# A change to a kernel

A Trainium2 kernel in raw Bass. Each change is traced through the code before it is run; then its result is given, and at the end why.

## The inputs

From the reference program:

~~~python
kernel_name = 'mk_conv_seq_d2_conv_nchw256_r2_a0c261'
~~~

The reference program's inputs, by name, type and shape:

~~~text
x: float32 [8, 128, 64, 64]
L0_conv_sa_wq: float32 [128, 128]
L0_conv_sa_wk: float32 [128, 128]
L0_conv_sa_wv: float32 [128, 128]
L0_conv_sa_wf: float32 [128, 128]
L0_conv_sa_bf: float32 [128]
L0_conv_ca_wq: float32 [128, 128]
L0_conv_ca_wk: float32 [128, 128]
L0_conv_ca_wv: float32 [128, 128]
L0_conv_ca_wf: float32 [128, 128]
L0_conv_ca_bf: float32 [128]
L0_conv_ln_self_g: float32 [128]
L0_conv_ln_self_b: float32 [128]
L0_conv_ln_cross_g: float32 [128]
L0_conv_ln_cross_b: float32 [128]
L0_conv_ffn_w1: float32 [128, 512]
L0_conv_ffn_b1: float32 [512]
L0_conv_ffn_w2: float32 [512, 128]
L0_conv_ffn_b2: float32 [128]
L0_conv_ln_out_g: float32 [128]
L0_conv_ln_out_b: float32 [128]
L1_conv_weight: float32 [128, 128, 3, 3]
L1_conv_gamma: float32 [128]
L1_conv_beta: float32 [128]
~~~

## The kernel

This version passes the check below. Parts that the changes do not touch are left out, as marked.

~~~python
from contextlib import ExitStack
from collections import namedtuple
import concourse.bass as bass
from concourse import mybir
ALU = mybir.AluOpType
ACT = mybir.ActivationFunctionType
AX = mybir.AxisListType
F32 = mybir.dt.float32
F16 = mybir.dt.float16
BF16 = mybir.dt.bfloat16
IMAGES, C, H, W = 8, 128, 64, 64
WIN = 8
TOK = WIN * WIN
HEADS = 8
DH = C // HEADS
STRIPS = H // WIN
SW = WIN * W
PAIRS = SW // (2 * TOK)
DOWN = 4
LH = H // DOWN
LT = LH * LH
LPAIRS = LT // (2 * TOK)
STRIDE = WIN // DOWN
KP = LH - STRIDE + WIN
DF = 512
FB = DF // C
VC = 96
MAP = W + 2
TAPS = 9
EPS = 1e-5
QS = DH ** -0.5
CHUNK = 1024
CHUNKS = H * W // CHUNK
PER = STRIPS // 2
Unit = namedtuple("Unit", "kind half par no pairs body crosses image i")
def attention_conv(nc, x, wq, wk, wv, wf, bias_rows, gains, shifts, b1, w1, w2, convw, bn, consts, out):
    with ExitStack() as ctx:
        def sb(name, shape, dt=F32):
            return ctx.enter_context(nc.sbuf_tensor(name, shape, dt))
        def bank(name):
            return ctx.enter_context(nc.psum_tensor(name, [128, 512], F32))
        def sem(name):
            return ctx.enter_context(nc.semaphore(name))
        self_out = nc.dram_tensor("self_out", (IMAGES * STRIPS, C, SW), F32, kind="Internal").ap()
        ffn_out = nc.dram_tensor("ffn_out", (IMAGES, C, H * W), F32, kind="Internal").ap()
# ... lines 46 to 54 left out
        headmask = sb("headmask", [128, 4])
# ... lines 56 to 64 left out
        xself = sb("xself", [128, 2, SW])
# ... lines 66 to 68 left out
        qc_hi = sb("qc_hi", [128, 8 * TOK], F16)
        qc_lo = sb("qc_lo", [128, 8 * TOK], F16)
        qm_hi = sb("qm_hi", [128, 2, 8, 4, TOK], F16)
        qm_lo = sb("qm_lo", [128, 2, 8, 4, TOK], F16)
# ... lines 73 to 94 left out
        smap = sb("smap", [128, MAP, MAP], BF16)
        yconv = sb("yconv", [128, IMAGES * H * W], F16)
        ystats = sb("ystats", [128, IMAGES * STRIPS, 6])
# ... lines 98 to 100 left out
        ps_proj, ps_hid, ps_max, ps_o, ps_t, ps_y = (
            bank(n) for n in ("ps_proj", "ps_hid", "ps_max", "ps_o", "ps_t", "ps_y"))
# ... lines 103 to 105 left out
        s_xself_in = [sem("s_xself_in0"), sem("s_xself_in1")]
# ... lines 107 to 116 left out
        s_rstd2 = sem("s_rstd2")
        s_q = sem("s_q")
        s_k = sem("s_k")
        s_v = sem("s_v")
        s_proj_free = sem("s_proj_free")
        s_qhi = sem("s_qhi")
        s_qm = sem("s_qm")
        s_khi = sem("s_khi")
        s_ot = sem("s_ot")
        s_oT = sem("s_oT")
        s_y = sem("s_y")
        s_stats = sem("s_stats")
        s_mv = sem("s_mv")
# ... lines 130 to 144 left out
        s_relu = sem("s_relu")
# ... lines 146 to 152 left out
        s_sign = sem("s_sign")
# ... lines 154 to 159 left out
        s_conv = sem("s_conv")
        s_yconv = sem("s_yconv")
        s_ystats = sem("s_ystats")
# ... lines 163 to 166 left out
        s_sum = sem("s_sum")
        def pair_at(units, n):
            for u in units:
                if u is None or n < u.pairs:
                    return None if u is None else (u, n)
                n -= u.pairs
        def head(do, u):
            do("gather", u)
            for stage in ("queries", "keys", "values"):
                do(stage, u)
            do("rough", u, 0)
            do("scores", u, 0)
            do("rough", u, 1)
        ends_mixed = {
            "cross": ({0: ((), ("turn",), ("project",)), 1: (("apply",), (), ("spread",)),
                       2: ((), ("hidden0",), ("hidden1",)), 3: ((), ("hidden2",), ("hidden3",))},
                      {0: ((), ("hidden4",), ()), 1: (("apply2",), (), ("out",))}),
            "self": ({2: ((), ("turn",), ("project",)), 3: (("apply",), (), ("spread",))},
                     {0: ((), (), ("pool",))})}
        ends_narrow = {
            "cross": ({0: ((), ("turn",), ("project",)), 1: (("apply",), (), ("spread",)), 2: ((), ("hidden0",), ()),
                       3: ((), ("hidden1", "hidden2"), ("hidden3", "hidden4"))},
                      {0: (("apply2",), ("out",), ())}),
            "self": ({0: ((), ("turn",), ("project",)), 1: (("apply",), (), ("spread",)), 2: ((), ("pool",), ())},
                     {})}
        def run_unit(do, u, older, before, after, narrow):
            starts = {1: ("queries", "keys"), 2: ("values",)} if narrow else {
                0: ("queries",), 1: ("keys",), 2: ("values",)}
            tables = ends_narrow if narrow else ends_mixed
            def ends(k, place):
                for unit_of, distance in ((older, 1), (before, 0)):
                    if unit_of is not None:
                        for stage in tables[unit_of.kind][distance].get(k, ((), (), ()))[place]:
                            do(stage, unit_of)
            for k in range(u.pairs):
                nxt = pair_at((u, after), k + 1)
                over = pair_at((u, after), k + 2)
                if nxt:
                    do("scores", *nxt)
                if over:
                    do("rough", *over)
                ends(k, 0)
                if after and k == 0:
                    do("gather", after)
                if after:
                    for stage in starts.get(k, ()):
                        do(stage, after)
                ends(k, 1)
                do("weigh", u, k)
                ends(k, 2)
        def unit(kind, half, par, no, body, crosses, image, i):
            return Unit(kind, half, par, no, LPAIRS if kind == "low" else PAIRS, body, crosses, image, i)
        def strips_of_image(do, fori, units_at):
            def body(i):
                units = units_at(i)
                earlier = units_at(i - 1)[-2:] if not (type(i) is int and i == 0) else [None, None]
                later = units_at(i + 1)[0] if not (type(i) is int and i == PER - 1) else None
                row = earlier + units + [later]
                for n in range(2, len(row) - 1):
                    run_unit(do, row[n], row[n - 2], row[n - 1], row[n + 1], len(units) == 2)
            head(do, units_at(0)[0])
            body(0)
            with fori(0, PER - 2) as i:
                body(i + 1)
            body(PER - 1)
            return units_at(PER - 1)[-2:]
        def finish(do, older, last, low, image):
            strips = list(range(STRIPS)) if image is not None else []
            def some_conv(count):
                for _ in range(min(count, len(strips))):
                    do("conv", image, strips.pop(0))
            if older.kind == "cross":
                if last.kind == "self":
                    do("hidden4", older)
                do("apply2", older)
                do("out", older)
            do("turn", last)
            do("project", last)
            if last.kind == "cross":
                do("apply", last)
                do("spread", last)
                for b in range(FB + 1):
                    do(f"hidden{b}", last)
                do("apply2", last)
                do("out", last)
                some_conv(STRIPS)
                return
            some_conv(1)
            do("apply", last)
            do("spread", last)
            do("pool", last)
            some_conv(1)
            do("make_low", low)
            do("queries", low)
            some_conv(1)
            do("keys", low)
            do("values", low)
            do("rough", low, 0)
            some_conv(1)
            do("scores", low, 0)
            do("rough", low, 1)
            do("scores", low, 1)
            do("weigh", low, 0)
            do("weigh", low, 1)
            some_conv(1)
            do("turn", low)
            do("project", low)
            some_conv(1)
            do("apply", low)
            do("spread", low)
            some_conv(STRIPS)
            do("pad_low", low)
        def walk(fori, do):
            per_image = 2 * STRIPS + 1
            older, last = strips_of_image(do, fori, lambda i: [
                unit("self", h, h, i * 2 + h, i, 0, 0, i) for h in range(2)])
            finish(do, older, last, unit("low", 0, 0, STRIPS, 0, 0, 0, 0), None)
            with fori(0, IMAGES - 1) as n:
                def pairs_of_units(i):
                    no = n * per_image + (i * 4 + (STRIPS + 1))
                    bc = n * PER + i
                    return [unit("cross" if u % 2 == 0 else "self", u // 2, u % 2, no + u,
                                 bc if u % 2 == 0 else bc + PER, bc * 2 + (u + 1) // 2, n, i) for u in range(4)]
                older, last = strips_of_image(do, fori, pairs_of_units)
                finish(do, older, last,
                       unit("low", 0, 0, n * per_image + (3 * STRIPS + 1), n + 1, n * STRIPS + STRIPS, n, 0), n)
            older, last = strips_of_image(do, fori, lambda i: [
                unit("cross", h, h, i * 2 + (h + STRIPS + 1 + (IMAGES - 1) * per_image), i + (IMAGES - 1) * PER,
                     (i + (IMAGES - 1) * PER) * 2 + h, IMAGES - 1, i) for h in range(2)])
            finish(do, older, last, None, IMAGES - 1)
        def telling(stages):
            return lambda stage, *what: stages[stage](*what) if stage in stages else None
        def loads_after(u):
            if u.kind == "low" or (type(u.no) is int and u.no < 2):
                return None
            narrow = type(u.image) is int
            return u.no - 1 if narrow else u.no - 3
        def step(u):
            return PAIRS // u.pairs
        def pair_no(u, k):
            return u.no * PAIRS + k * step(u)
        def query_source(u):
            return xlow[:, :] if u.kind == "low" else (xself if u.kind == "self" else xcross)[:, u.half, :]
        def key_source(u):
            return xpatch[:, u.half, :] if u.kind == "cross" else query_source(u)
        def which(u):
            return 1 if u.kind == "cross" else 0
# ... lines 314 to 326 left out
        def _(sp):
            for to, src in setup_loads:
                sp.dma_start(to, src).then_inc(s_setup, 16)
            sp.wait_ge(s_prep_v, 2)
            for r in range(PAIRS):
                for part, src in ((0, brow_hi), (1, brow_lo)):
                    sp.dma_start(brow[part:part + 1, :, r, :],
                                 src[:, :].rearrange("p (a c) -> p a c", a=3)).then_inc(s_brow, 16)
            def load_tokens(u):
                strip = bass.ds(u.body * 2 + u.half, 1)
                if loads_after(u) is not None:
                    sp.wait_ge(s_y, loads_after(u))
                if u.kind == "self":
                    sp.dma_start(xself[:, u.half, :], x[strip, :, :].rearrange("a c t -> (a c) t")
                                 ).then_inc(s_xself_in[u.half], 16)
                if u.kind == "cross":
                    sp.wait_ge(s_self_stored[u.half], u.body * 16 + 16)
                    sp.dma_start(xcross[:, u.half, :], self_out[strip, :, :].rearrange("a c t -> (a c) t")
                                 ).then_inc(s_xcross[u.half], 16)
            walk(nc.sync.Fori, telling({"queries": load_tokens}))
            for h in range(2):
                sp.wait_ge(s_x2_stored[h], 16 * IMAGES * PER)
            def chunk(dram, image, q):
                return dram[bass.ds(image, 1), :, q * CHUNK:(q + 1) * CHUNK].rearrange("a c t -> (a c) t")
            def load(image, q):
                sp.wait_ge(s_last_out[q], image * 16)
                sp.dma_start(lastx[:, q, :], chunk(ffn_out, image, q)).then_inc(s_last_in[q], 16)
            def store(image, q):
                sp.wait_ge(s_sum, image * CHUNKS + q + 1)
                sp.dma_start(chunk(out, image, q), lastx[:, q, :]).then_inc(s_last_out[q], 16)
# ... lines 357 to 366 left out
            for q in range(CHUNKS):
                sp.wait_ge(s_last_out[q], 16 * IMAGES)
        @block.tensor
        def _(pe):
            mm = nc.tensor.matmul
            def project(u, kind):
                w = (wq_sb if kind == "q" else wk_sb)[:, which(u), :]
                src = (query_source(u) if kind == "q" else key_source(u)).rearrange(
                    "c (p w t) -> c p w t", w=2, t=TOK)
                n = u.pairs * TOK
                for g in range(2):
                    for win in range(2):
                        last = mm(ps_proj[64 * win:64 * win + 64, g * n:(g + 1) * n], w[:, 64 * g:64 * g + 64],
                                  src[:, :, win, :], start=True, stop=True, skip_group_check=True)
                last.then_inc(s_q if kind == "q" else s_k, 1)
            def project_q(u):
                if u.kind == "self":
                    pe.wait_ge(s_xself_in[u.half], u.body * 16 + 16)
                elif u.kind == "cross":
                    pe.wait_ge(s_xcross[u.half], u.body * 16 + 16)
                else:
                    pe.wait_ge(s_xlow, u.body + 1)
                pe.wait_ge(s_proj_free, u.no * 3)
                project(u, "q")
            def project_k(u):
                if u.kind == "cross":
                    pe.wait_ge(s_xpatch, u.body * 2 + (u.half + 1))
                pe.wait_ge(s_proj_free, u.no * 3 + 1)
                project(u, "k")
            def project_v(u):
                pe.wait_ge(s_proj_free, u.no * 3 + 2)
                src = key_source(u)
                for p in range(u.pairs):
                    last = mm(ps_proj[:, C * p:C * p + C], src[:, C * p:C * p + C], wv_sb[:, which(u), :],
                              start=True, stop=True, skip_group_check=True)
                last.then_inc(s_v, 1)
            def rough_scores(u, k):
                if k == 0:
                    pe.wait_ge(s_qm, u.no + 1)
                    pe.wait_ge(s_khi, u.no + 1)
                for j in range(4):
                    a = (j // 2) * u.pairs + k
                    last = mm(ps_max[:, 128 * j:128 * j + 128],
                              qm_hi[:, u.par, a, 2 * (j % 2):2 * (j % 2) + 2, :].rearrange("p h t -> p (h t)"),
                              ks_hi[:, u.par, a, :, :].rearrange("p w t -> p (w t)"),
                              start=True, stop=True, skip_group_check=True)
                last.then_inc(s_max, step(u))
            def scores(u, k):
                ps = ps_s[k % 2]
                if k == 0:
                    pe.wait_ge(s_proj_free, u.no * 3 + 2)
                for g in range(2):
                    a = g * u.pairs + k
                    for n, (kk, qq) in enumerate(((ks_hi, qm_hi), (ks_hi, qm_lo), (ks_lo, qm_hi))):
                        mm(ps[:, 256 * g:256 * g + 256], kk[:, u.par, a, :, :].rearrange("p w t -> p (w t)"),
                           qq[:, u.par, a, :, :].rearrange("p h t -> p (h t)"),
                           start=(g == 0 and n == 0), stop=False, skip_group_check=True)
                pe.wait_ge(s_negb, pair_no(u, k) + step(u))
                for j in range(4):
                    last = mm(ps[:, 128 * j:128 * j + 128],
                              negmax_b[:, k % 2, 2 * j:2 * j + 2, :].rearrange("p w t -> p (w t)"),
                              identb[:, :], start=False, stop=True, skip_group_check=True)
                last.then_inc(s_s, step(u))
            def weigh(u, k):
                if k == 0:
                    pe.wait_ge(s_proj_free, u.no * 3 + 3)
                pe.wait_ge(s_prob, pair_no(u, k) + step(u))
                pe.wait_ge(s_on, pair_no(u, k))
                for j in range(4):
                    last = mm(ps_o[:, VC * j:VC * j + VC], prob[:, k % 2, 128 * j:128 * j + 128],
                              vb[:, u.par, 4 * k + j, :], start=True, stop=True, skip_group_check=True)
                last.then_inc(s_pv, step(u))
            def turn_heads(u):
                pe.wait_ge(s_on, u.no * PAIRS + PAIRS)
                pe.wait_ge(s_xt_out, u.no)
                pe.wait_ge(s_sign, u.crosses)
                for p in range(u.pairs):
                    last = mm(ps_t[:, C * p:C * p + C], onorm[:, u.par, p, :], ident[:, :], is_transpose=True,
                              start=True, stop=True, skip_group_check=True)
                last.then_inc(s_ot, 1)
                residual(u, query_source(u), which(u))
            def residual(u, src, bias):
                for p in range(u.pairs):
                    mm(ps_y[:, C * p:C * p + C], src[:, C * p:C * p + C], ident[:, :], is_transpose=True,
                       start=(p == 0), stop=False, skip_group_check=True)
                mm(ps_y[:, 0:C * u.pairs], ones2[:, :],
                   brow[:, bias, 0:u.pairs, :].rearrange("p a c -> p (a c)"), start=False, stop=False,
                   skip_group_check=True)
            def project_out(u):
                pe.wait_ge(s_oT, u.no + 1)
                for p in range(u.pairs):
                    last = mm(ps_y[:, C * p:C * p + C], oT[:, C * p:C * p + C], wf_sb[:, which(u), :],
                              start=False, stop=True, skip_group_check=True)
                last.then_inc(s_y, 1)
            def turn_tokens(pairs, done):
                for p in range(pairs):
                    last = mm(ps_t[:, C * p:C * p + C], xn[:, C * p:C * p + C], ident[:, :], is_transpose=True,
                              start=True, stop=True, skip_group_check=True)
                last.then_inc(done, 1)
            def spread(u):
                pe.wait_ge(s_xn, u.no + 1)
                turn_tokens(u.pairs, s_xt)
            def hidden(u, b):
                if b == 0:
                    pe.wait_ge(s_xt_out, u.no + 1)
                    pe.wait_ge(s_yconv, u.image * STRIPS)
                pe.wait_ge(s_relu, u.crosses * FB + b)
                if b < FB:
                    mm(ps_hid[:, :], w1_sb[:, C * b:C * b + C], xf[:, :], start=True, stop=True,
                       skip_group_check=True).then_inc(s_hid, 1)
                if b == 0:
                    residual(u, xf, 2)
                else:
                    for p in range(PAIRS):
                        last = mm(ps_y[:, C * p:C * p + C], hid[:, b - 1, C * p:C * p + C], w2_sb[:, b - 1, :],
                                  start=False, stop=(b == FB), skip_group_check=True)
                if b == FB:
                    last.then_inc(s_y2, 1)
            def turn_out(u):
                pe.wait_ge(s_xn2, u.crosses + 1)
                turn_tokens(PAIRS, s_xt2)
            def conv(image, s):
                if s == 0:
                    pe.wait_ge(s_sign, image * STRIPS + STRIPS)
                    pe.wait_ge(s_relu, image * STRIPS * FB + STRIPS * FB)
                else:
                    pe.wait_ge(s_yconv, image * STRIPS + s)
                for t in range(TAPS):
                    dy, dx = t // 3, t % 3
                    last = mm(ps_hid[:, :].rearrange("p (r w) -> p r w", r=WIN), convs[:, t, :],
                              smap[:, WIN * s + dy:WIN * s + dy + WIN, dx:dx + W],
                              start=(t == 0), stop=(t == TAPS - 1), skip_group_check=True)
                last.then_inc(s_conv, 1)
            pe.wait_ge(s_setup, 16 * len(setup_loads))
            pe.wait_ge(s_brow, 16 * 2 * PAIRS)
            pe.wait_ge(s_prep_v, 3)
            pe.wait_ge(s_prep_a, 1)
# ... lines 504 to 510 left out
                "out": turn_out, "conv": conv}))
        @block.scalar
        def _(act):
            activation = nc.scalar.activation
            def take_q(u):
                act.wait_ge(s_q, u.no + 1)
                n = 2 * u.pairs * TOK
                activation(qc_hi[:, 0:n], ps_proj[:, 0:n], ACT.Identity, scale=QS).then_inc(s_qhi, 1)
            def take_k(u):
                act.wait_ge(s_k, u.no + 1)
                a = 2 * u.pairs
                for win in range(2):
                    r = slice(64 * win, 64 * win + 64)
                    last = activation(ks_hi[r, u.par, 0:a, win, :],
                                      ps_proj[r, 0:a * TOK].rearrange("p (a t) -> p a t", a=a), ACT.Identity)
                last.then_inc(s_khi, 1)
            def take_v(u):
                act.wait_ge(s_v, u.no + 1)
                a = 4 * u.pairs
                for win in range(2):
                    r = slice(64 * win, 64 * win + 64)
                    last = activation(vb[r, u.par, 0:a, 32 * win:32 * win + 32],
                                      ps_proj[r, 0:a * 32].rearrange("p (a t) -> p a t", a=a), ACT.Identity)
                last.then_inc(s_proj_free, 1)
            def exponentials(u, k):
                act.wait_ge(s_s, pair_no(u, k) + step(u))
                activation(prob[:, k % 2, :], ps_s[k % 2][:, :], ACT.Exp).then_inc(s_prob, step(u))
            def take_turned(u):
                act.wait_ge(s_ot, u.no + 1)
                n = u.pairs * C
                src = ps_t[:, 0:n].rearrange("p (a h t) -> p a h t", h=2, t=TOK)
                to = oT[:, 0:n].rearrange("p (a w t) -> p a w t", w=2, t=TOK)
                for win in range(2):
                    for h2 in range(2):
                        last = activation(to[64 * h2:64 * h2 + 64, :, win, :], src[64 * win:64 * win + 64, :, h2, :],
                                          ACT.Identity)
                last.then_inc(s_oT, 1)
            def take_output(u):
                act.wait_ge(s_xt, u.no + 1)
                if u.kind == "self":
                    act.wait_ge(s_self_stored[u.half], u.body * 16)
                    act.wait_ge(s_colsum, u.body * 2 + u.half)
                    to = xa[:, u.half, :]
                elif u.kind == "cross":
                    to = xf[:, :]
                else:
                    act.wait_ge(s_kv0, u.body)
                    to = low_out[:, :]
                m = which(u)
                activation(to, ps_t[:, 0:u.pairs * C], ACT.Identity, bias=shift[:, m:m + 1],
                           scale=gain[:, m:m + 1]).then_inc(s_xt_out, 1)
            def store_self(u):
                act.wait_ge(s_xt_out, u.no + 1)
                act.dma_start(self_out[bass.ds(u.body * 2 + u.half, 1), :, :].rearrange("a c t -> (a c) t"),
                              xa[:, u.half, :]).then_inc(s_self_stored[u.half], 16)
            def take_hidden(u, b):
                act.wait_ge(s_hid, u.crosses * FB + b + 1)
                activation(hid[:, b, :], ps_hid[:, :], ACT.Relu, bias=b1_sb[:, b:b + 1]).then_inc(s_relu, 1)
            def take_out(u):
                act.wait_ge(s_xt2, u.crosses + 1)
                act.wait_ge(s_x2_stored[u.half], u.body * 16)
                src = ps_t[:, :].rearrange("p (v r w) -> p v r w", v=WIN, r=WIN)
                activation(x2[:, u.half, :].rearrange("p (r v w) -> p v r w", r=WIN, v=WIN), src, ACT.Identity,
                           bias=shift[:, 2:3], scale=gain[:, 2:3]).then_inc(s_x2, 1)
                act.wait_ge(s_conv, u.image * STRIPS)
                rows = smap[:, bass.ds(u.i * 2 * WIN + (u.half * WIN + 1), WIN), 1:1 + W]
                activation(rows.rearrange("p r (v w) -> p v r w", v=WIN), src, ACT.Sign,
                           bias=shift[:, 2:3], scale=gain[:, 2:3]).then_inc(s_sign, 1)
                act.wait_ge(s_x2, u.crosses + 1)
                act.dma_start(ffn_out[bass.ds(u.image, 1), :, bass.ds(u.i * 2 * SW + u.half * SW, SW)
                                      ].rearrange("a c t -> (a c) t"),
                              x2[:, u.half, :]).then_inc(s_x2_stored[u.half], 16)
            def take_conv(image, s):
                act.wait_ge(s_conv, image * STRIPS + s + 1)
                activation(yconv[:, bass.ds(image * H * W + s * SW, SW)], ps_hid[:, :], ACT.Identity
                           ).then_inc(s_yconv, 1)
            act.wait_ge(s_setup, 16 * len(setup_loads))
            activation(convs[:, :, :].rearrange("p a b -> p (a b)"),
                       hid[:, 0:3, :].rearrange("p a b -> p (a b)")[:, 0:TAPS * C], ACT.Sign).then_inc(s_prep_a, 1)
            act.wait_ge(s_prep_v, 3)
            act.wait_ge(s_prep_g, 2)
            act.wait_ge(s_prep_a, 1)
            walk(nc.scalar.Fori, telling({
                "queries": take_q, "keys": take_k, "values": take_v, "scores": exponentials, "turn": take_turned,
# ... lines 595 to 597 left out
                "conv": take_conv}))
            act.wait_ge(s_bnab, 3)
            with nc.scalar.Fori(0, IMAGES) as i:
                for q in range(CHUNKS):
                    act.wait_ge(s_sum, i * CHUNKS + (q - 1) if q else i * CHUNKS)
                    activation(lasty[:, q % 2, :], yconv[:, bass.ds(i * H * W + q * CHUNK, CHUNK)], ACT.Identity,
                               bias=bnv[:, 6:7], scale=bnv[:, 4:5]).then_inc(s_affine, 1)
        @block.vector
        def _(dve):
            v = nc.vector
            def split_q(u):
                dve.wait_ge(s_qhi, u.no + 1)
                a = 2 * u.pairs
                v.scalar_tensor_tensor(out=qc_lo[:, 0:a * TOK], in0=ps_proj[:, 0:a * TOK], scalar=QS,
                                       in1=qc_hi[:, 0:a * TOK], op0=ALU.mult, op1=ALU.subtract
                                       ).then_inc(s_proj_free, 1)
                dve.wait_ge(s_proj_free, u.no * 3 + 1)
                for src, to in ((qc_hi, qm_hi), (qc_lo, qm_lo)):
                    for h in range(4):
                        last = v.tensor_scalar(to[:, u.par, 0:a, h, :],
                                               src[:, 0:a * TOK].rearrange("p (a t) -> p a t", a=a),
                                               headmask[:, h:h + 1], None, ALU.mult)
                last.then_inc(s_qm, 1)
            def split_k(u):
                dve.wait_ge(s_khi, u.no + 1)
                a = 2 * u.pairs
                for win in range(2):
                    r = slice(64 * win, 64 * win + 64)
                    last = v.tensor_tensor(ks_lo[r, u.par, 0:a, win, :],
                                           ps_proj[r, 0:a * TOK].rearrange("p (a t) -> p a t", a=a),
                                           ks_hi[r, u.par, 0:a, win, :], ALU.subtract)
                last.then_inc(s_proj_free, 1)
            def maxima(u, k):
                dve.wait_ge(s_max, pair_no(u, k) + step(u))
                v.tensor_reduce(negmax[:, k % 2, :], ps_max[:, :].rearrange("p (a t) -> p a t", t=TOK), AX.X,
                                ALU.max, negate=True).then_inc(s_neg, step(u))
                dve.wait_ge(s_neg, pair_no(u, k) + step(u))
                v.tensor_copy(negmax_b[:, k % 2, :, :],
                              negmax[:, k % 2, :].unsqueeze(2).to_broadcast([128, 8, TOK])
                              ).then_inc(s_negb, step(u))
            def normalise(u, k):
                dve.wait_ge(s_pv, pair_no(u, k) + step(u))
                blocks = ps_o[:, 0:4 * VC].rearrange("p (j c) -> p j c", j=4)
                v.reciprocal(rden[:, k % 2, :, :], blocks[:, :, 64:66]).then_inc(s_rden, step(u))
                dve.wait_ge(s_rden, pair_no(u, k) + step(u))
                for h2 in range(2):
                    r = slice(64 * h2, 64 * h2 + 64)
                    last = v.tensor_tensor(
                        onorm[r, u.par, k, :].rearrange("p (w j d) -> p j w d", w=2, j=4),
                        blocks[r, :, 0:64].rearrange("p j (w h d) -> p j w h d", w=2, h=2)[:, :, :, h2, :],
                        rden[r, k % 2, :, :].unsqueeze(3).to_broadcast([64, 4, 2, DH]), ALU.mult)
                last.then_inc(s_on, step(u))
            def norm_stats(pairs, count, done, stats_done, mv_done):
                dve.wait_ge(done, count)
                for p in range(pairs):
                    last = v.bn_stats(stats[:, p, :], ps_y[:, C * p:C * p + C])
                last.then_inc(stats_done, 1)
                dve.wait_ge(stats_done, count)
                dve.sem_inc(s_aggr, 1)
                for p in range(pairs):
                    last = v.bn_aggr(mv[:, p, :], stats[:, p, :])
                last.then_inc(mv_done, 1)
            def norm_apply(pairs, count, rstd_done, done):
                dve.wait_ge(rstd_done, count)
                for p in range(pairs):
                    last = v.tensor_scalar(xn[:, C * p:C * p + C], ps_y[:, C * p:C * p + C], mv[:, p, 0:1],
                                           rstd[:, p:p + 1], ALU.subtract, ALU.mult)
                last.then_inc(done, 1)
            def stats1(u):
                norm_stats(u.pairs, u.no + 1, s_y, s_stats, s_mv)
            def apply1(u):
                norm_apply(u.pairs, u.no + 1, s_rstd, s_xn)
            def stats2(u):
                norm_stats(PAIRS, u.crosses + 1, s_y2, s_stats2, s_mv2)
            def apply2(u):
                norm_apply(PAIRS, u.crosses + 1, s_rstd2, s_xn2)
            def pool(u):
                strip = u.body * 2 + u.half
                dve.wait_ge(s_xt_out, u.no + 1)
                dve.wait_ge(s_pooled, strip)
                v.tensor_reduce(colsum[:, :], xa[:, u.half, :].rearrange("p (a f) -> p a f", f=DOWN), AX.X,
                                ALU.add).then_inc(s_colsum, 1)
                dve.wait_ge(s_colsum, strip + 1)
                v.tensor_reduce(low_sum[:, bass.ds(u.i * 2 + u.half, 1), :].rearrange("p a (w c) -> p (a w) c", c=2),
                                colsum[:, :].rearrange("p (w r c) -> p w c r", r=DOWN, c=2), AX.X,
                                ALU.add).then_inc(s_pooled, 1)
            def make_low(low):
                dve.wait_ge(s_pooled, low.body * STRIPS + STRIPS)
                q = LH // WIN
                for wi in range(q):
                    last = v.tensor_scalar(
                        xlow[:, :].rearrange("p (a b s t) -> p a b s t", a=q, b=q, s=4)[:, wi, :, :, :],
                        low_sum[:, 4 * wi:4 * wi + 4, :].rearrange("p s (b t) -> p b s t", b=q),
                        1.0 / (DOWN * DOWN), None, ALU.mult)
                last.then_inc(s_xlow, 1)
            def pad_low(low):
                dve.wait_ge(s_xt_out, low.no + 1)
                dve.wait_ge(s_xpatch, low.body * STRIPS)
                q = LH // WIN
                for wi in range(q):
# ... lines 698 to 703 left out
                                src[:, q * wi + wj, :, :, r, :])
                last.then_inc(s_kv0, 1)
                dve.wait_ge(s_kv0, low.body + 1)
                v.tensor_copy(kvpad[:, 0:LH, LH:KP], kvpad[:, 0:LH, 0:KP - LH]).then_inc(s_kv1, 1)
                dve.wait_ge(s_kv1, low.body + 1)
                v.tensor_copy(kvpad[:, LH:KP, :], kvpad[:, 0:KP - LH, :]).then_inc(s_kv, 1)
            def conv_stats(image, s):
                dve.wait_ge(s_yconv, image * STRIPS + s + 1)
                v.bn_stats(ystats[:, bass.ds(image * STRIPS + s, 1), :].rearrange("p a b -> p (a b)"),
                           yconv[:, bass.ds(image * H * W + s * SW, SW)]).then_inc(s_ystats, 1)
            dve.wait_ge(s_setup, 16 * len(setup_loads))
            v.tensor_copy(brow_hi[:, :], brow_f[:, :]).then_inc(s_prep_v, 1)
            dve.wait_ge(s_prep_v, 1)
            v.tensor_tensor(brow_lo[:, :], brow_f[:, :], brow_hi[:, :], ALU.subtract).then_inc(s_prep_v, 1)
            v.tensor_copy(ones2[:, :], ones2_f[:, :])
            v.tensor_copy(identb[:, :], ident[:, :])
# ... lines 720 to 723 left out
            walk(nc.vector.Fori, telling({
                "queries": split_q, "keys": split_k, "rough": maxima, "weigh": normalise, "project": stats1,
                "apply": apply1, "hidden4": stats2, "apply2": apply2, "pool": pool, "make_low": make_low,
                "pad_low": pad_low, "conv": conv_stats}))
            dve.wait_ge(s_ystats, IMAGES * STRIPS)
            v.bn_aggr(bnv[:, 0:2], ystats[:, :, :].rearrange("p a b -> p (a b)")).then_inc(s_bn, 1)
            dve.wait_ge(s_bnr, 2)
            v.tensor_tensor(bnv[:, 4:5], bnv[:, 3:4], bn_sb[:, 0:1], ALU.mult).then_inc(s_bnab, 1)
            dve.wait_ge(s_bnab, 1)
            v.tensor_tensor(bnv[:, 5:6], bnv[:, 0:1], bnv[:, 4:5], ALU.mult).then_inc(s_bnab, 1)
            dve.wait_ge(s_bnab, 2)
            v.tensor_tensor(bnv[:, 6:7], bn_sb[:, 1:2], bnv[:, 5:6], ALU.subtract).then_inc(s_bnab, 1)
# ... lines 736 to 740 left out
        @block.gpsimd
        def _(pool):
            g = nc.gpsimd
            def inv_sqrt(pairs, count, mv_done, var_done, rstd_done):
                pool.wait_ge(mv_done, count)
                g.tensor_tensor(vareps[:, 0:pairs], mv[:, 0:pairs, 1], eps[:, 0:pairs], ALU.add).then_inc(var_done, 1)
                pool.wait_ge(var_done, count)
                g.tensor_tensor(rstd[:, 0:pairs], vareps[:, 0:pairs], half_neg[:, 0:pairs], ALU.pow
                                ).then_inc(rstd_done, 1)
            def rstd1(u):
                inv_sqrt(u.pairs, u.no + 1, s_mv, s_var, s_rstd)
            def rstd2(u):
                inv_sqrt(PAIRS, u.crosses + 1, s_mv2, s_var2, s_rstd2)
            def gather(u):
                if u.kind != "cross":
                    return
                pool.wait_ge(s_kv, u.image + 1)
                pool.wait_ge(s_y, loads_after(u))
                pool.sem_inc(s_gather, 1)
                rows = kvpad[:, bass.ds(u.i * 2 * STRIDE + u.half * STRIDE, WIN), :]
                for win in range(STRIPS):
                    last = g.tensor_copy(
                        xpatch[:, u.half, TOK * win:TOK * win + TOK].rearrange("p (r c) -> p r c", r=WIN),
                        rows[:, :, STRIDE * win:STRIDE * win + WIN])
                last.then_inc(s_xpatch, 1)
# ... lines 766 to 777 left out
def kernel(**inputs):
# ... lines 779 to 808 left out
    for name, t in arrays.items():
        t = np.ascontiguousarray(t)
        maps["in_" + name] = t
        args[name] = nc.dram_tensor("in_" + name, t.shape, F32, kind="ExternalInput").ap()
    out = nc.dram_tensor("out_0", (IMAGES, C, H * W), F32, kind="ExternalOutput").ap()
# ... lines 814 to 817 left out
~~~

## The check

Each version is built for the chip and then run in the instruction-level simulator with its race detector on. The run must end, and the outputs must be finite and agree with the reference within bounds. A version can fail by a data race, a semaphore race, a deadlock, NaN or inf, wrong values, a read of memory that it has not written, or a refusal by the build. The simulator fills memory that was never written with NaN and refuses most reads of bytes that still belong to an earlier tile.

## Change 1, to the kernel above

~~~diff
--- before.py
+++ after.py
@@ -120,7 +120,8 @@
         s_v = sem("s_v")
         s_proj_free = sem("s_proj_free")
         s_qhi = sem("s_qhi")
-        s_qm = sem("s_qm")
+        s_qm_hi = sem("s_qm_hi")
+        s_qm_lo = sem("s_qm_lo")
         s_khi = sem("s_khi")
         s_ot = sem("s_ot")
         s_oT = sem("s_oT")
@@ -170,23 +171,35 @@
                 if u is None or n < u.pairs:
                     return None if u is None else (u, n)
                 n -= u.pairs
-        def head(do, u):
+        def head(do, u, low):
+            if low is not None and u.kind == "cross":
+                do("apply", low)
+                do("spread", low)
+                do("pad_low", low)
+                low = None
             do("gather", u)
-            for stage in ("queries", "keys", "values"):
-                do(stage, u)
+            do("queries", u)
+            if low is not None:
+                do("apply", low)
+            do("keys", u)
+            if low is not None:
+                do("spread", low)
+            do("values", u)
+            if low is not None:
+                do("pad_low", low)
             do("rough", u, 0)
             do("scores", u, 0)
             do("rough", u, 1)
         ends_mixed = {
             "cross": ({0: ((), ("turn",), ("project",)), 1: (("apply",), (), ("spread",)),
                        2: ((), ("hidden0",), ("hidden1",)), 3: ((), ("hidden2",), ("hidden3",))},
-                      {0: ((), ("hidden4",), ()), 1: (("apply2",), (), ("out",))}),
+                      {0: ((), ("hidden4",), ()), 1: (("apply2",), (), ("out",)), 3: ((), ("conv",), ())}),
             "self": ({2: ((), ("turn",), ("project",)), 3: (("apply",), (), ("spread",))},
                      {0: ((), (), ("pool",))})}
         ends_narrow = {
             "cross": ({0: ((), ("turn",), ("project",)), 1: (("apply",), (), ("spread",)), 2: ((), ("hidden0",), ()),
                        3: ((), ("hidden1", "hidden2"), ("hidden3", "hidden4"))},
-                      {0: (("apply2",), ("out",), ())}),
+                      {0: (("apply2",), ("out",), ()), 1: ((), ("conv",), ())}),
             "self": ({0: ((), ("turn",), ("project",)), 1: (("apply",), (), ("spread",)), 2: ((), ("pool",), ())},
                      {})}
         def run_unit(do, u, older, before, after, narrow):
@@ -197,15 +210,20 @@
                 for unit_of, distance in ((older, 1), (before, 0)):
                     if unit_of is not None:
                         for stage in tables[unit_of.kind][distance].get(k, ((), (), ()))[place]:
-                            do(stage, unit_of)
+                            if stage != "conv":
+                                do(stage, unit_of)
+                            elif not narrow and not (type(unit_of.i) is int and unit_of.i + unit_of.half == 0):
+                                do("conv", unit_of, unit_of.i * 2 + (unit_of.half - 1))
+                            elif narrow and unit_of.half == 1:
+                                do("conv", unit_of, unit_of.i)
             for k in range(u.pairs):
                 nxt = pair_at((u, after), k + 1)
                 over = pair_at((u, after), k + 2)
+                ends(k, 0)
                 if nxt:
                     do("scores", *nxt)
                 if over:
                     do("rough", *over)
-                ends(k, 0)
                 if after and k == 0:
                     do("gather", after)
                 if after:
@@ -216,7 +234,7 @@
                 ends(k, 2)
         def unit(kind, half, par, no, body, crosses, image, i):
             return Unit(kind, half, par, no, LPAIRS if kind == "low" else PAIRS, body, crosses, image, i)
-        def strips_of_image(do, fori, units_at):
+        def strips_of_image(do, fori, low, units_at):
             def body(i):
                 units = units_at(i)
                 earlier = units_at(i - 1)[-2:] if not (type(i) is int and i == 0) else [None, None]
@@ -224,83 +242,99 @@
                 row = earlier + units + [later]
                 for n in range(2, len(row) - 1):
                     run_unit(do, row[n], row[n - 2], row[n - 1], row[n + 1], len(units) == 2)
-            head(do, units_at(0)[0])
+            head(do, units_at(0)[0], low)
             body(0)
             with fori(0, PER - 2) as i:
                 body(i + 1)
             body(PER - 1)
             return units_at(PER - 1)[-2:]
-        def finish(do, older, last, low, image):
-            strips = list(range(STRIPS)) if image is not None else []
-            def some_conv(count):
-                for _ in range(min(count, len(strips))):
-                    do("conv", image, strips.pop(0))
-            if older.kind == "cross":
-                if last.kind == "self":
-                    do("hidden4", older)
-                do("apply2", older)
-                do("out", older)
-            do("turn", last)
-            do("project", last)
+        def finish(do, older, last, low):
+            if last.kind == "self":
+                for stage in ("turn", "project", "apply", "spread", "pool"):
+                    do(stage, last)
+                ends = []
+            elif low is not None:
+                do("pool", older)
+                ends = ["turn", "project", "apply", "spread", "hidden0", "hidden1", "hidden2", "hidden3", "hidden4"]
+            else:
+                for stage in ("apply2", "out"):
+                    do(stage, older)
+                for strip, stage in enumerate(("turn", "project", "apply"), PER - 1):
+                    do(stage, last)
+                    do("conv", older, strip)
+                for stage in ("spread", "hidden0", "hidden1", "hidden2", "hidden3", "hidden4", "apply2", "out"):
+                    do(stage, last)
+                for strip in range(2 * PER - 2, STRIPS):
+                    do("conv", last, strip)
+                return
+            def end():
+                if ends:
+                    do(ends.pop(0), last)
+            end()
+            do("make_low", low)
+            do("queries", low)
+            end()
+            end()
+            do("keys", low)
+            end()
+            do("values", low)
+            end()
+            do("rough", low, 0)
+            end()
+            do("scores", low, 0)
+            do("rough", low, 1)
+            end()
+            do("scores", low, 1)
+            end()
+            do("weigh", low, 0)
+            end()
+            do("weigh", low, 1)
             if last.kind == "cross":
-                do("apply", last)
-                do("spread", last)
-                for b in range(FB + 1):
-                    do(f"hidden{b}", last)
                 do("apply2", last)
                 do("out", last)
-                some_conv(STRIPS)
-                return
-            some_conv(1)
-            do("apply", last)
-            do("spread", last)
-            do("pool", last)
-            some_conv(1)
-            do("make_low", low)
-            do("queries", low)
-            some_conv(1)
-            do("keys", low)
-            do("values", low)
-            do("rough", low, 0)
-            some_conv(1)
-            do("scores", low, 0)
-            do("rough", low, 1)
-            do("scores", low, 1)
-            do("weigh", low, 0)
-            do("weigh", low, 1)
-            some_conv(1)
             do("turn", low)
+            if last.kind == "cross":
+                do("conv", last, STRIPS - 2)
             do("project", low)
-            some_conv(1)
-            do("apply", low)
-            do("spread", low)
-            some_conv(STRIPS)
-            do("pad_low", low)
+            if last.kind == "cross":
+                do("conv", last, STRIPS - 1)
         def walk(fori, do):
             per_image = 2 * STRIPS + 1
-            older, last = strips_of_image(do, fori, lambda i: [
+            older, last = strips_of_image(do, fori, None, lambda i: [
                 unit("self", h, h, i * 2 + h, i, 0, 0, i) for h in range(2)])
-            finish(do, older, last, unit("low", 0, 0, STRIPS, 0, 0, 0, 0), None)
+            low = unit("low", 0, 0, STRIPS, 0, 0, 0, 0)
+            finish(do, older, last, low)
             with fori(0, IMAGES - 1) as n:
                 def pairs_of_units(i):
                     no = n * per_image + (i * 4 + (STRIPS + 1))
                     bc = n * PER + i
-                    return [unit("cross" if u % 2 == 0 else "self", u // 2, u % 2, no + u,
-                                 bc if u % 2 == 0 else bc + PER, bc * 2 + (u + 1) // 2, n, i) for u in range(4)]
-                older, last = strips_of_image(do, fori, pairs_of_units)
-                finish(do, older, last,
-                       unit("low", 0, 0, n * per_image + (3 * STRIPS + 1), n + 1, n * STRIPS + STRIPS, n, 0), n)
-            older, last = strips_of_image(do, fori, lambda i: [
+                    return [unit("self" if u % 2 == 0 else "cross", u // 2, u % 2, no + u,
+                                 bc + PER if u % 2 == 0 else bc, bc * 2 + u // 2, n, i) for u in range(4)]
+                low = unit("low", 0, 0, n * per_image + STRIPS, n, n * STRIPS, n, 0)
+                older, last = strips_of_image(do, fori, low, pairs_of_units)
+                finish(do, older, last, unit("low", 0, 0, n * per_image + (3 * STRIPS + 1), n + 1,
+                                             n * STRIPS + STRIPS, n, 0))
+            low = unit("low", 0, 0, (IMAGES - 1) * per_image + STRIPS, IMAGES - 1, (IMAGES - 1) * STRIPS,
+                       IMAGES - 1, 0)
+            older, last = strips_of_image(do, fori, low, lambda i: [
                 unit("cross", h, h, i * 2 + (h + STRIPS + 1 + (IMAGES - 1) * per_image), i + (IMAGES - 1) * PER,
                      (i + (IMAGES - 1) * PER) * 2 + h, IMAGES - 1, i) for h in range(2)])
-            finish(do, older, last, None, IMAGES - 1)
+            finish(do, older, last, None)
+        def convolved(u):
+            if type(u.image) is int:
+                return u.image * STRIPS + (2 * PER - 2 if type(u.i) is int and u.i * 2 + u.half == STRIPS - 1 else u.i)
+            if type(u.i) is int and u.i == 0:
+                return u.image * STRIPS
+            return u.image * STRIPS + (u.i * 2 + (u.half - 1))
         def telling(stages):
             return lambda stage, *what: stages[stage](*what) if stage in stages else None
         def loads_after(u):
             if u.kind == "low" or (type(u.no) is int and u.no < 2):
                 return None
             narrow = type(u.image) is int
-            return u.no - 1 if narrow else u.no - 3
+            if type(u.i) is int and u.i == 0:
+                return u.no - (1 if narrow else 2)
+            return u.no - (1 if narrow else 3)
         def step(u):
             return PAIRS // u.pairs
         def pair_no(u, k):
@@ -402,7 +436,7 @@
                 last.then_inc(s_v, 1)
             def rough_scores(u, k):
                 if k == 0:
-                    pe.wait_ge(s_qm, u.no + 1)
+                    pe.wait_ge(s_qm_hi, u.no + 1)
                     pe.wait_ge(s_khi, u.no + 1)
                 for j in range(4):
                     a = (j // 2) * u.pairs + k
@@ -414,6 +448,7 @@
             def scores(u, k):
                 ps = ps_s[k % 2]
                 if k == 0:
+                    pe.wait_ge(s_qm_lo, u.no + 1)
                     pe.wait_ge(s_proj_free, u.no * 3 + 2)
                 for g in range(2):
                     a = g * u.pairs + k
@@ -469,7 +504,7 @@
             def hidden(u, b):
                 if b == 0:
                     pe.wait_ge(s_xt_out, u.no + 1)
-                    pe.wait_ge(s_yconv, u.image * STRIPS)
+                    pe.wait_ge(s_yconv, convolved(u))
                 pe.wait_ge(s_relu, u.crosses * FB + b)
                 if b < FB:
                     mm(ps_hid[:, :], w1_sb[:, C * b:C * b + C], xf[:, :], start=True, stop=True,
@@ -485,16 +520,14 @@
             def turn_out(u):
                 pe.wait_ge(s_xn2, u.crosses + 1)
                 turn_tokens(PAIRS, s_xt2)
-            def conv(image, s):
-                if s == 0:
-                    pe.wait_ge(s_sign, image * STRIPS + STRIPS)
-                    pe.wait_ge(s_relu, image * STRIPS * FB + STRIPS * FB)
-                else:
-                    pe.wait_ge(s_yconv, image * STRIPS + s)
+            def conv(u, strip):
+                pe.wait_ge(s_sign, u.image * STRIPS + (strip + (1 if type(strip) is int and strip == STRIPS - 1 else 2)))
+                pe.wait_ge(s_relu, u.crosses * FB + FB)
+                pe.wait_ge(s_yconv, u.image * STRIPS + strip)
                 for t in range(TAPS):
                     dy, dx = t // 3, t % 3
                     last = mm(ps_hid[:, :].rearrange("p (r w) -> p r w", r=WIN), convs[:, t, :],
-                              smap[:, WIN * s + dy:WIN * s + dy + WIN, dx:dx + W],
+                              smap[:, bass.ds(strip * WIN + dy, WIN), dx:dx + W],
                               start=(t == 0), stop=(t == TAPS - 1), skip_group_check=True)
                 last.then_inc(s_conv, 1)
             pe.wait_ge(s_setup, 16 * len(setup_loads))
@@ -514,8 +547,14 @@
             activation = nc.scalar.activation
             def take_q(u):
                 act.wait_ge(s_q, u.no + 1)
-                n = 2 * u.pairs * TOK
-                activation(qc_hi[:, 0:n], ps_proj[:, 0:n], ACT.Identity, scale=QS).then_inc(s_qhi, 1)
+                a = 2 * u.pairs
+                activation(qc_hi[:, 0:a * TOK], ps_proj[:, 0:a * TOK], ACT.Identity, scale=QS).then_inc(s_qhi, 1)
+                act.wait_ge(s_qhi, u.no + 1)
+                for h in range(4):
+                    last = activation(qm_hi[:, u.par, 0:a, h, :],
+                                      qc_hi[:, 0:a * TOK].rearrange("p (a t) -> p a t", a=a), ACT.Identity,
+                                      scale=headmask[:, h:h + 1])
+                last.then_inc(s_qm_hi, 1)
             def take_k(u):
                 act.wait_ge(s_k, u.no + 1)
                 a = 2 * u.pairs
@@ -580,9 +619,9 @@
                 act.dma_start(ffn_out[bass.ds(u.image, 1), :, bass.ds(u.i * 2 * SW + u.half * SW, SW)
                                       ].rearrange("a c t -> (a c) t"),
                               x2[:, u.half, :]).then_inc(s_x2_stored[u.half], 16)
-            def take_conv(image, s):
-                act.wait_ge(s_conv, image * STRIPS + s + 1)
-                activation(yconv[:, bass.ds(image * H * W + s * SW, SW)], ps_hid[:, :], ACT.Identity
+            def take_conv(u, strip):
+                act.wait_ge(s_conv, u.image * STRIPS + (strip + 1))
+                activation(yconv[:, bass.ds(u.image * H * W + strip * SW, SW)], ps_hid[:, :], ACT.Identity
                            ).then_inc(s_yconv, 1)
             act.wait_ge(s_setup, 16 * len(setup_loads))
             activation(convs[:, :, :].rearrange("p a b -> p (a b)"),
@@ -612,12 +651,11 @@
                                        in1=qc_hi[:, 0:a * TOK], op0=ALU.mult, op1=ALU.subtract
                                        ).then_inc(s_proj_free, 1)
                 dve.wait_ge(s_proj_free, u.no * 3 + 1)
-                for src, to in ((qc_hi, qm_hi), (qc_lo, qm_lo)):
-                    for h in range(4):
-                        last = v.tensor_scalar(to[:, u.par, 0:a, h, :],
-                                               src[:, 0:a * TOK].rearrange("p (a t) -> p a t", a=a),
-                                               headmask[:, h:h + 1], None, ALU.mult)
-                last.then_inc(s_qm, 1)
+                for h in range(4):
+                    last = v.tensor_scalar(qm_lo[:, u.par, 0:a, h, :],
+                                           qc_lo[:, 0:a * TOK].rearrange("p (a t) -> p a t", a=a),
+                                           headmask[:, h:h + 1], None, ALU.mult)
+                last.then_inc(s_qm_lo, 1)
             def split_k(u):
                 dve.wait_ge(s_khi, u.no + 1)
                 a = 2 * u.pairs
@@ -707,10 +745,10 @@
                 v.tensor_copy(kvpad[:, 0:LH, LH:KP], kvpad[:, 0:LH, 0:KP - LH]).then_inc(s_kv1, 1)
                 dve.wait_ge(s_kv1, low.body + 1)
                 v.tensor_copy(kvpad[:, LH:KP, :], kvpad[:, 0:KP - LH, :]).then_inc(s_kv, 1)
-            def conv_stats(image, s):
-                dve.wait_ge(s_yconv, image * STRIPS + s + 1)
-                v.bn_stats(ystats[:, bass.ds(image * STRIPS + s, 1), :].rearrange("p a b -> p (a b)"),
-                           yconv[:, bass.ds(image * H * W + s * SW, SW)]).then_inc(s_ystats, 1)
+            def conv_stats(u, strip):
+                dve.wait_ge(s_yconv, u.image * STRIPS + (strip + 1))
+                v.bn_stats(ystats[:, bass.ds(u.image * STRIPS + strip, 1), :].rearrange("p a b -> p (a b)"),
+                           yconv[:, bass.ds(u.image * H * W + strip * SW, SW)]).then_inc(s_ystats, 1)
             dve.wait_ge(s_setup, 16 * len(setup_loads))
             v.tensor_copy(brow_hi[:, :], brow_f[:, :]).then_inc(s_prep_v, 1)
             dve.wait_ge(s_prep_v, 1)
~~~

### Trace

1. The hunks in order.
- Semaphores: `s_qm` splits into `s_qm_hi` and `s_qm_lo`.
- `head`: takes `low` and weaves in its apply, spread and pad_low.
- Tables: a `conv` entry joins both cross tables.
- `run_unit`: passes (unit, strip) to `conv`; `ends(k, 0)` moves ahead of scores and rough.
- `finish`: rewritten, with the low unit interleaved with the last cross.
- `walk`: self now precedes cross; new `crosses` and `body`.
- `convolved` is new; `loads_after` has a case for i = 0.
- PE: waits on the split semaphores; `conv` slices `smap` dynamically.
- ACT: `take_q` writes `qm_hi`; `take_conv` is reindexed.
- DVE: `split_q` keeps only `qm_lo`; `conv_stats` is reindexed.

2. `qm_hi` on ACT. `qc_hi` is written with `.then_inc(s_qhi, 1)`, then `act.wait_ge(s_qhi, u.no + 1)` precedes the four reads, so the same-engine read-after-write has its semaphore. Can `qm_hi[:, u.par]` still be in use? Its old readers are matmuls issued before `project(u, "q")`; the Trainium skill's TensorE page says matmuls complete in program order, and `act.wait_ge(s_q, u.no + 1)` follows that projection. DVE reads `qc_hi` in the subtract before its `s_proj_free` increment, and the next projection waits for `u.no * 3`. Operands: `headmask[:, h:h + 1]` is an fp32 per-partition scale, legal on ACT, and `act.wait_ge(s_setup, ...)` and the prep waits precede the walk. Values 0/1 keep fp16 exact. The filling of `headmask` is left out.

3. Split consumers. `rough_scores` reads only `qm_hi` and `ks_hi`, covered by `s_qm_hi` and `s_khi`. `scores` at k = 0 waits `s_qm_lo` and `3*no+2`, covering `qm_lo` and `ks_lo`. Both new semaphores gain one per unit, low included, matching `u.no + 1`.

4. Numbering. Units of image n are 17n+9 to 17n+24, in order S, C, S, C; the closing low is 17n+25 = 17(n+1)+8, which is what `head` receives next. `crosses = bc*2 + u//2` gives 0, 0, 1, 1, the count of crosses before each unit. Self bodies are bc+4, cross bodies bc, so cross loads read strips stored in the previous image.

5. `loads_after`. For i ≥ 1 mixed, `no-3` means unit no-4, the previous user of the same half, is projected. At i = 0: no = 17n+9 waits 17n+7, so unit 17n+6 is done; the last self half 0 is 17n+4 (unit 6 in the opening phase). no = 17n+10 waits for unit 17n+7, after cross half 0 at 17n+5. no = 17n+11 waits for the low, after self half 1 at 17n+6 (unit 7 in the opening phase). no = 17n+12 waits for unit 17n+9, past 17n+7. Final phase: 128 waits 127, and cross half 0 was 124; 129 waits 128. All cover reuse, and none waits on a later stage: the gather for 17n+12 runs in S1's k = 0, while S0 projected during C0.

6. Convolution, mixed. Running C number c, older is C number c-1, so the strip is `i*2 + half - 1` = c-2. C(0,0) is skipped by the integer test; in body(1) the older C(0,1) gives strip 0; in body(3) C(3,0) gives 5. `finish` does 6 and 7: eight in all. `conv` reads rows 8s to 8s+9, needing strips s-1, s and s+1, hence sign count s+2, or 8 for s = 7. The older cross's `out` is at k = 1 and `conv` at k = 3, so the signs are already issued.

7. Does `ps_hid` get overwritten early? `conv` waits `crosses*FB + FB` relus, the last hidden writes before it, and `s_yconv` at its own strip number. Hidden0 of C number c then waits `image*8 + c - 1`; strips 0 to c-2 are done, exactly that. C(0,0) and C(0,1) both wait image*8, and a symbolic i of 0 with half 1 evaluates the same. No PE write meets the ACT read.

8. Convolution, narrow. Running (i,1), older is (i-1,1), strip i-1: strips 0, 1, 2. Hidden0 of (i,0) runs at k = 2 after that conv: count i, equal to `u.i`. Hidden0 of (i,1) runs in the next unit: still i. `finish` does 3, 4, 5, then hidden0 of (3,1) waits 56+6 from `2 * PER - 2`; then 6 and 7. Strip 5 needs sign 63; the older's out, cross 62, supplies it first.

9. `smap` reuse: `act.wait_ge(s_conv, u.image * STRIPS)` holds a new image until all eight convs of the old one are done. Within an image, strip c's rows are not read by convs up to c-2.

10. `finish`, mixed. Nine `end()` calls meet nine entries; apply2 and out follow, then low's turn, which waits `s_sign` of n*8+8, supplied. `pool(older)` is the last self strip, so `make_low` sees 8(n+1)+8. Low uses par 0, last C par 1; the previous par 0 unit was weighed and turned before. `ps_s` and `prob` are free because every weigh of C precedes.

11. `head` with low. Low and the next unit share par 0; is `vb`, `ks` or `onorm` lost? Low's weigh and turn were issued on PE before the new projections, so those buffers are free. PE: queries, keys, spread(low), values; DVE: split_q, apply, split_k, pad_low; ACT: take_q, take_k, take_output, take_v. Each wait points to an earlier stage. The printed wait in `pad_low`, `s_xpatch` ≥ 8*body, holds `kvpad` until old gathers finish; gathers wait `s_kv` at image+1, and for a cross head pad_low precedes gather. `pad_low` is partly left out.

12. `ps_t`, `ps_y`, `xn`, `mv`. Running C: hidden4 k = 0, apply2 and out k = 1, turn(S) k = 2 under `s_sign`. Running S: C's turn, apply, spread, hidden. Stats and apply alternate, so `mv` and `rstd` are never overwritten before use. Moving `ends(k, 0)` only puts apply before maxima on DVE; its rstd comes from an earlier project or hidden4.

13. `smap[:, bass.ds(strip * WIN + dy, WIN), dx:dx + W]` is a new register-offset moving operand on PE, still 128 by 512 with partitions from dim 0. Offsets stay within 0 to 58 of 66. The Trainium skill does not say how many registers nine such offsets take; that is the remaining doubt.

14. No race, cycle or wrong count was found. The riskiest new access is hidden0 writing `ps_hid` after interleaved convs; `pe.wait_ge(s_yconv, convolved(u))` closes it. The forecast is a pass.

Verdict before the run: it passes the check (chance of passing: 87 in 100).

### Result

The version passed the check.

## Why change 1 passed

A near version failed with a data race:

~~~text
RaceCondition: Single-core race (core 0)
READ(xself) without proper synchronization with prior op WRITE(xself) that updates s_xself_in0 to 80, but this READ only waited on s_xself_in0 >= 64. The prior op is SDMA packets on HWDGE queue of SP (qSPDynamicHW) engines 0,1,2,3,4,5,6,7,8,9,10,11,12,13,14,15 (#39 on engine 0).
Prior Instruction I-141 :  SP DMACopy out=[dt.float32@xself_set:[[1024, 128], [1, 512]], R64[SP_bcreg0_lo:SP_bcreg0_hi]] in=[dt.float32@in_x_set:R[SP_tmp_139][[512, 128], [1, 512]], R64[SP_bcreg0_lo:SP_bcreg0_hi]] queue=qSPDynamicHW mode=Copy oob_is_err=True cce_op=AluOpType.bypass single_packet=False ant_dge_precooked=True  update:S[s_xself_in0]+=16
[cut]
~~~

From that version to this one:

~~~diff
--- before.py
+++ after.py
@@ -333,5 +333,7 @@
                 return None
             narrow = type(u.image) is int
-            return u.no - 1 if narrow else u.no - 3
+            if type(u.i) is int and u.i == 0:
+                return u.no - (1 if narrow else 2)
+            return u.no - (1 if narrow else 3)
         def step(u):
             return PAIRS // u.pairs
~~~

The easiest place to break is the hand-over from the opening phase to the mixed one. Opening units 0 to 7 are all self, so unit 6 (body 3) is the last reader of `xself` half 0. The first mixed unit, 9, now is self, half 0, body 0 + `PER` = 4, and reloads that half.

The near version waits `s_y` for `u.no - 3` = 6, which covers units 0 to 5 and leaves unit 6 free to read still. Its message fits: the write raises `s_xself_in0` to 4*16+16 = 80, and the read waited for 3*16+16 = 64, which is unit 6's wait in `project_q`. The part of the message shown names no reader instruction. By the printed order it is the residual in unit 6's `turn_heads`: unit 6's projections are issued on PE before unit 5's `project_out`, whose increment makes `s_y` 6, so only the residual can still be to come.

The present code gives `u.no - (1 if narrow else 2)` = 7 at i = 0. `s_y` = 7 means unit 6's `project_out` has completed, and its reads stand earlier in the PE queue; the Trainium skill states that matmuls complete in program order. Unit 11, half 1, needs unit 7, and either form covers it (8 or 9). From i = 1 the previous user of a half is unit no-4, so no-3 suffices. The counting rule comes from the code, the need for order from the message. A chip run is not run.

The trace in hindsight. The forecast was right. Step 5 decided it: it took the opening phase apart from later images, found that unit 9 must wait for unit 6, and gave the wait as 17n+7, which is 7 there. Recounted, its other values hold: 10, 11 and 12 wait 8, 9 and 10, and 128 waits 127.

Step 14 named `ps_hid` as the riskiest access; the near run points instead to `xself`, which step 5 had closed. The result settles the doubt of step 13 as far as build and simulator go: the nine register offsets were accepted. Step 2 rested on the left-out filling of `headmask`, and step 11 on the partly left-out `pad_low`; the pass agrees with both.

To carry over. When the order of unit kinds changes in a loop whose buffer-reuse wait is a fixed distance in unit numbers, recount that distance at the hand-over from each earlier phase, where the last user of the same half may stand closer than in the steady loop.
